# A change to a kernel

A Trainium2 kernel in raw Bass. Each change is traced through the code before it is run; then its result is given, and at the end why.

## The inputs

From the reference program:

~~~python
kernel_name = 'mk_lm_tower_d1_tok_ids1024_r4_5637e9'
~~~

The reference program's inputs, by name, type and shape:

~~~text
x: int32 [2, 1024]
L0_tok_domain_map: int32 [50257]
L0_tok_emb_table: float32 [50257, 256]
L0_tok_W_exp: float32 [8, 32, 256]
L0_tok_W_proj: float32 [8, 256, 32]
L0_attn_qkv_w: float32 [768, 256]
L0_attn_out_proj_w: float32 [256, 256]
L0_attn_out_gate_w: float32 [256, 256]
L0_attn_out_gate_b: float32 [256]
L0_attn_decay_param: float32 [8]
L0_attn_conv_w: float32 [256, 1, 4]
L0_attn_conv_b: float32 [256]
L0_attn_pw_w: float32 [256, 256]
L0_attn_gate_w: float32 [256, 512]
L0_attn_w1: float32 [704, 256]
L0_attn_w2: float32 [704, 256]
L0_attn_w3: float32 [256, 704]
L0_attn_norm1_w: float32 [256]
L0_attn_norm2_w: float32 [256]
L0_ffn_w1: float32 [256, 1024]
L0_ffn_b1: float32 [1024]
L0_ffn_w2: float32 [1024, 256]
L0_ffn_b2: float32 [256]
~~~

## The kernel

This version passes the check below. Parts that the changes do not touch are left out, as marked.

~~~python
import concourse.bass as bass
from concourse import mybir
from contextlib import ExitStack
B, T, D = 2, 1024, 256
N_DOM, EXP = 8, 32
NH = 8
KS = 4
INTER = 704
FF = 1024
P = 128
CH = 512
NC = B * T // CH
TT = CH // P
KD = D // P
HALO = KS - 1
UP = (INTER + P - 1) // P
INTER_TAIL = INTER - (UP - 1) * P
KF = FF // P
ROUND_256 = 1.5 * 2.0 ** 15
ROUND_4 = 1.5 * 2.0 ** 21
SEG = 0.25
V_NORM1, V_NORM2 = 0, KD
V_CONVW = 2 * KD
V_CONVB = V_CONVW + KD * KS
V_GATEB = V_CONVB + KD
V_DECAY = V_GATEB + KD
V_DOM = V_DECAY + KD
V_B1 = V_DOM + KD
V_EPS_LN = V_B1 + KF
V_EPS_RMS = V_EPS_LN + 1
V_LEFT = V_EPS_RMS + 1
V_RIGHT = V_LEFT + 1
V_MHALF = V_RIGHT + 1
NV = V_MHALF + 1
def lm_tower_kernel(nc, ids, emb, dommap, vec, ident, ones_in, headcols, b2bc, w_exp, w_proj, w_qkv, w_pw,
# ... lines 36 to 40 left out
    ALU = mybir.AluOpType
    ACT = mybir.ActivationFunctionType
    ctx = ExitStack()
    with ctx:
        def sb(name, shape, dt=fp32):
            return ctx.enter_context(nc.sbuf_tensor(name, shape, dt))
        def sem(name):
            return ctx.enter_context(nc.semaphore(name))
# ... lines 49 to 51 left out
        ones = sb("ones", [P, P])
# ... lines 53 to 61 left out
        wf2 = sb("wf2", [P, KF, D])
# ... lines 63 to 66 left out
        wf1_hi, wf1_lo = sb("wf1_hi", [P, KD, FF], fp32r), sb("wf1_lo", [P, KD, FF], fp32r)
# ... lines 68 to 74 left out
        h0_kept = sb("h0_kept", [P, TT * D])
# ... lines 76 to 82 left out
        x_hi, x_lo = sb("x_hi", [P, KD, CH], fp32r), sb("x_lo", [P, KD, CH], fp32r)
# ... lines 84 to 110 left out
        zsq = sact
        msz = sb("msz", [P, 2, TT])
        diag = sb("diag", [P, TT, P])
        h1 = sb("h1", [P, TT * D])
# ... lines 115 to 117 left out
        nn = sb("nn", [P, TT * D])
        h2 = nn[:, :].rearrange("p (m n) -> p m n", m=KD)
        ring = sb("ring", [P, 10, CH])
        xq, seg, gl, gr, dx = (ring[:, 2 * i:2 * i + 2, :] for i in range(5))
# ... lines 122 to 128 left out
        pa = [ctx.enter_context(nc.psum_tensor(f"pa{i}", [P, CH], fp32)) for i in range(4)]
        pf = [ctx.enter_context(nc.psum_tensor(f"pf{i}", [P, CH], fp32)) for i in range(4)]
# ... lines 131 to 155 left out
        msz_ok = sem("msz_ok")
# ... lines 157 to 189 left out
        h1_ok = sem("h1_ok")
# ... lines 191 to 200 left out
        attn_ok = sem("attn_ok")
# ... lines 202 to 209 left out
        act3_ok = sem("act3_ok")
        sact_ok = sem("sact_ok")
        nT_ps = sem("nT_ps")
        nT_hi_ok = sem("nT_hi_ok")
# ... lines 214 to 224 left out
        yT_ps = sem("yT_ps")
# ... lines 226 to 238 left out
        mixed_ok = sem("mixed_ok")
# ... lines 240 to 244 left out
        nT_lo_ok = sem("nT_lo_ok")
        hid_ps = sem("hid_ps")
        xq_ok = sem("xq_ok")
        hq_ok = sem("hq_ok")
        out_ps = sem("out_ps")
# ... lines 250 to 254 left out
        def col(j, n=1):
            return vecs[:, j:j + n]
        def col4(j):
            return vecs[:, j:j + 1].broadcast_to([P, TT])
        def flat(w):
            return w[:, :, :].rearrange("p k n -> p (k n)")
        def as32(x):
            return x.bitcast(fp32)
        def wait_prev(eng, s, n, c):
            if not isinstance(c, int):
                eng.wait_ge(s, c * n)
            elif c > 0:
                eng.wait_ge(s, c * n)
        def up_bank(j):
            return 2 * ((j + 1) % 2)
# ... lines 270 to 307 left out
            def inverse_root(dst, src, done):
                nc.gpsimd.tensor_tensor(dst, src, col4(V_MHALF), ALU.pow).then_inc(done, 1)
# ... lines 310 to 322 left out
            def key_value(c):
                for m in range(KD):
                    pool.wait_ge(kk_ok, 2 * c + m + 1)
                    pool.wait_ge(vv_ok, 2 * c + m + 1)
                    nc.gpsimd.tensor_tensor(kv[:, m, :], kk[:, m, :], vv[:, m, :], ALU.mult).then_inc(kv_ok, 1)
            def z_norm(c):
                pool.wait_ge(msz_ok, c + 1)
                wait_prev(pool, diag_ok, TT, c)
                inverse_root(msz[:, 1, :], msz[:, 0, :], rz_ok)
            def ln2(c):
                pool.wait_ge(mv2_ok, 3 * c + 3)
                wait_prev(pool, nn_ok, TT, c)
                inverse_root(rs2[:, :], mv2[:, :, 2], rstd2_ok)
            def slope(c, g):
                pool.wait_ge(gelu_ok, 2 * KF * c + 2 * g + 2)
                nc.gpsimd.tensor_tensor(gr[:, g % 2, :], gr[:, g % 2, :], gl[:, g % 2, :], ALU.subtract).then_inc(dg_ok, 1)
                pool.wait_ge(dg_ok, KF * c + g + 1)
                pool.wait_ge(dx_ok, KF * c + g + 1)
                nc.gpsimd.tensor_tensor(dx[:, g % 2, :], dx[:, g % 2, :], gr[:, g % 2, :], ALU.mult).then_inc(dxg_ok, 1)
# ... lines 342 to 371 left out
        def _(act):
            def copy_psum(dst, src, done, scale=1.0):
                nc.scalar.activation(dst, src, ACT.Copy, scale=scale).then_inc(done, 1)
            def token_in(c):
                wait_prev(act, glma_ok, 2, c)
                for m in range(KD):
                    act.wait_ge(baseT_ps, 2 * c + m + 1)
                    copy_psum(baseT[:, m, :], pa[m][:, :], baseT_ok)
                act.wait_ge(dom_ps, c + 1)
                copy_psum(dom_rows[:, :], pa[2][:, :], dom_rows_ok)
            def rms_scale(c):
                act.wait_ge(rms1_ok, c + 1)
                for t in range(TT):
                    act.wait_ge(y_ok, TT * c + t + 1)
                    nc.scalar.activation(hn[:, t * D:(t + 1) * D], y[:, t * D:(t + 1) * D], ACT.Copy, scale=rs1[:, 3, t:t + 1]
                                         ).then_inc(hn_ok, 1)
            def norm_in(c):
                act.wait_ge(halo_in, c + 1)
                wait_prev(act, lma_ok, 2, c)
                for m in range(KD):
                    act.wait_ge(hnT_ps, 2 * c + m + 1)
                    nc.scalar.activation(x_hi[:, m, :], pa[m][:, :], ACT.Copy, scale=col(V_NORM1 + m)).then_inc(hn_hi_ok, 1)
                    nc.scalar.activation(hnT[:, m, HALO:], pa[m][:, :], ACT.Copy, scale=col(V_NORM1 + m)).then_inc(hnT_ok, 1)
            def keys_in(c):
                wait_prev(act, gomv_ok, 2, c)
                for m in range(KD):
                    act.wait_ge(k_ps, 2 * c + m + 1)
                    nc.scalar.activation(kneg[:, m, :], pa[2 + m][:, :], ACT.Relu, scale=-1.0).then_inc(kneg_ok, 1)
                for m in range(KD):
                    act.wait_ge(kneg_ok, 2 * c + m + 1)
                    nc.scalar.activation(kneg[:, m, :], kneg[:, m, :], ACT.Exp, scale=-1.0).then_inc(kexp_ok, 1)
            def values_queries_in(c):
                for m in range(KD):
                    act.wait_ge(v_ps, 2 * c + m + 1)
                    copy_psum(vv[:, m, :], pa[m][:, :], vv_ok)
                for m in range(KD):
                    act.wait_ge(q_ps, 2 * c + m + 1)
                    nc.scalar.activation(qneg[:, m, :], pa[2 + m][:, :], ACT.Relu, scale=-1.0).then_inc(qneg_ok, 1)
                for m in range(KD):
                    act.wait_ge(qneg_ok, 2 * c + m + 1)
                    nc.scalar.activation(qneg[:, m, :], qneg[:, m, :], ACT.Exp, scale=-1.0).then_inc(qexp_ok, 1)
            def conv_tanh(c):
                for m in range(KD):
                    act.wait_ge(conv_step, 2 * KS * c + KD * (KS - 1) + m + 1)
                    nc.scalar.activation(conv[:, m, :], conv2[:, m, :], ACT.Tanh, scale=0.5).then_inc(tconv_ok, 1)
            def keep_h0(c):
                wait_prev(act, h1_ok, 2, c)
                act.wait_ge(h0_ok, 2 * c + 2)
                nc.scalar.activation(h0_kept[:, :], h0[:, :], ACT.Copy).then_inc(kept_ok, 1)
            def local_out(c):
                for m in range(KD):
                    act.wait_ge(local_ps, 2 * c + m + 1)
                    copy_psum(local[:, m, :], pa[m][:, :], local_ok, scale=0.5)
            def widen(c):
                act.wait_ge(rden_ok, c + 1)
                act.wait_ge(state_out, 2 * c + 1)
                nc.scalar.activation(rden_wide[:, :, :].rearrange("p m n -> p (m n)").rearrange("p (h e) -> p h e", e=D // NH),
                                     dens[:, 1, :].unsqueeze(2).broadcast_to([P, TT * NH, D // NH]), ACT.Copy
                                     ).then_inc(wide_ok, 1)
            def gate_tanh(c):
                for m in range(KD):
                    act.wait_ge(gate_ps, 2 * c + m + 1)
                    nc.scalar.activation(gate[:, m, :], pa[m][:, :], ACT.Tanh, scale=0.5, bias=half_gateb[:, m:m + 1]
                                         ).then_inc(gate_ok, 1)
            def attn_out(c):
                for m in range(KD):
                    act.wait_ge(attn_ps, 2 * c + m + 1)
                    copy_psum(attn[:, m, :], pa[2 + m][:, :], attn_ok)
            def mix_tanh(c):
                for m in range(KD):
                    act.wait_ge(mix_ps, 2 * c + m + 1)
                    nc.scalar.activation(gmix[:, m, :], pa[m][:, :], ACT.Tanh, scale=0.5).then_inc(gmix_ok, 1)
            def z_square(c):
                for m in range(KD):
                    act.wait_ge(z_ok, 2 * c + m + 1)
                    nc.scalar.activation(zsq[:, m, :], z[:, m, :], ACT.Square).then_inc(zsq_ok, 1)
                act.wait_ge(ms_ps, c + 1)
                nc.scalar.activation(msz[:, 0, :], pf[3][:, 0:TT], ACT.Identity, scale=1.0 / D, bias=col(V_EPS_RMS)).then_inc(msz_ok, 1)
            def z_split(c):
                for m in range(KD):
                    act.wait_ge(h2_ok, 2 * c + m + 1)
                    nc.scalar.activation(x_hi[:, m, :], h2[:, m, :], ACT.Copy).then_inc(h2_hi_ok, 1)
            def up_silu(c, j):
                act.wait_ge(up_ps, UP * c + j + 1)
                if j >= 2:
                    act.wait_ge(act3_ok, UP * c + j - 1)
                w = P if j < UP - 1 else INTER_TAIL
                nc.scalar.activation(sact[0:w, j % 2, :], pf[up_bank(j)][0:w, :], ACT.Silu).then_inc(sact_ok, 1)
            def n_in(c):
                for m in range(KD):
                    act.wait_ge(nT_ps, 2 * c + m + 1)
                    copy_psum(x_hi[:, m, :], pf[2 + m][:, :], nT_hi_ok)
            def gelu_ends(c, g):
                act.wait_ge(seg_ok, KF * c + g + 1)
                if g >= 2:
                    act.wait_ge(yq_ok, KF * c + g - 1)
                else:
                    wait_prev(act, yq_ok, KF, c)
                nc.scalar.activation(gl[:, g % 2, :], seg[:, g % 2, :], ACT.Gelu, bias=col(V_LEFT)).then_inc(gelu_ok, 1)
                nc.scalar.activation(gr[:, g % 2, :], seg[:, g % 2, :], ACT.Gelu, bias=col(V_RIGHT)).then_inc(gelu_ok, 1)
            act.wait_ge(ld_vec, 16)
            nc.scalar.activation(decay[:, :], col(V_DECAY, KD), ACT.Sigmoid).then_inc(decay_sig, 1)
            nc.scalar.activation(half_gateb[:, :], col(V_GATEB, KD), ACT.Copy, scale=0.5).then_inc(half_ok, 1)
            act.wait_ge(ld_qkv, 16)
            nc.scalar.activation(flat(wqkv_hi), stage_qkv, ACT.Copy).then_inc(qkv_hi_ok, 1)
            token_in(0)
            act.wait_ge(ld_f1, 16)
            nc.scalar.activation(flat(wf1_hi), stage_f1, ACT.Copy).then_inc(f1_hi_ok, 1)
            rms_scale(0)
            keep_h0(0)
# ... lines 482 to 495 left out
            with act.Fori(1, NC) as c:
                f = c - 1
                token_in(c)
                for j in range(4):
                    up_silu(f, j)
                rms_scale(c)
                for j in range(4, UP):
                    up_silu(f, j)
                norm_in(c)
                conv_tanh(c)
                keys_in(c)
# ... lines 507 to 511 left out
                gelu_ends(f, 0)
                gelu_ends(f, 1)
                gelu_ends(f, 2)
                gelu_ends(f, 3)
                gate_tanh(c)
                gelu_ends(f, 4)
                gelu_ends(f, 5)
                attn_out(c)
                gelu_ends(f, 6)
                gelu_ends(f, 7)
                mix_tanh(c)
                z_square(c)
                z_split(c)
            last = NC - 1
            for j in range(UP):
                up_silu(last, j)
# ... lines 528 to 531 left out
        def _(dve):
            def doms(c):
                dve.wait_ge(got, 32 * TT * (c + 1))
                wait_prev(dve, dom_ps, 1, c)
                nc.vector.tensor_copy(dom_cols[:, :, :], dom_now[:, :].unsqueeze(2).broadcast_to([P, TT, P])
                                      ).then_inc(dom_cols_ok, 1)
            def mask(c):
                dve.wait_ge(dom_rows_ok, c + 1)
                for m in range(KD):
                    dve.wait_ge(exp_ps, 2 * c + m + 1)
                    nc.vector.scalar_tensor_tensor(masked[:, m, :], dom_rows[:, :], col(V_DOM + m), pa[m][:, :],
                                                   ALU.is_equal, ALU.mult).then_inc(masked_ok, 1)
            def moments(bn, mv, c, stats, part, done):
                dve.wait_ge(stats, (TT + 1) * (c + 1))
                nc.vector.tensor_tensor(mv[:, :, 3], bn[:, :, 1], bn[:, :, 4], ALU.subtract).then_inc(part, 1)
                nc.vector.tensor_tensor(mv[:, :, 0], bn[:, :, 1], bn[:, :, 4], ALU.add).then_inc(part, 1)
                nc.vector.tensor_tensor(mv[:, :, 1], bn[:, :, 2], bn[:, :, 5], ALU.add).then_inc(part, 1)
                dve.wait_ge(part, 4 * c + 1)
                nc.vector.scalar_tensor_tensor(mv[:, :, 3], mv[:, :, 3], 0.25, mv[:, :, 3], ALU.mult, ALU.mult).then_inc(part, 1)
# ... lines 551 to 571 left out
            def token_norm(c):
                wait_prev(dve, yT_ps, 2, c)
                wait_prev(dve, hn_ok, TT, c)
                dve.wait_ge(rstd1_ok, c + 1)
                for t in range(TT):
                    nc.vector.tensor_scalar(y[:, t * D:(t + 1) * D], h0[:, t * D:(t + 1) * D], mv1[:, t, 0:1], rs1[:, 0, t:t + 1],
                                            ALU.subtract, ALU.mult).then_inc(y_ok, 1)
            def norm_split(c):
                for m in range(KD):
                    dve.wait_ge(hn_hi_ok, 2 * c + m + 1)
                    dve.wait_ge(hnT_ok, 2 * c + m + 1)
                    nc.vector.tensor_tensor(x_lo[:, m, :], hnT[:, m, HALO:], as32(x_hi[:, m, :]), ALU.subtract).then_inc(hn_lo_ok, 1)
# ... lines 584 to 596 left out
            def conv_silu(c):
                for m in range(KD):
                    dve.wait_ge(tconv_ok, 2 * c + m + 1)
                    nc.vector.scalar_tensor_tensor(sconv[:, m, :], conv[:, m, :], 1.0, conv2[:, m, :], ALU.add, ALU.mult
                                                   ).then_inc(sconv_ok, 1)
            def keys(c):
                for m in range(KD):
                    dve.wait_ge(kexp_ok, 2 * c + m + 1)
                    nc.vector.scalar_tensor_tensor(kk[:, m, :], pa[2 + m][:, :], 1.0, kneg[:, m, :],
                                                   ALU.add, ALU.max).then_inc(kk_ok, 1)
                nc.vector.tensor_copy(state[:, :], states[:, bass.ds(c, 1), :].rearrange("p a s -> p (a s)")).then_inc(state_in, 1)
                dve.wait_ge(state_in, c + 1)
            def queries(c):
                for m in range(KD):
                    dve.wait_ge(qexp_ok, 2 * c + m + 1)
                    nc.vector.scalar_tensor_tensor(qq[:, m, :], pa[2 + m][:, :], 1.0, qneg[:, m, :],
                                                   ALU.add, ALU.max).then_inc(qq_ok, 1)
            def scans(c, run, src, m, s):
                nc.vector.tensor_tensor_scan(run[:, m, :], decay[:, m:m + 1].broadcast_to([P, CH]), src[:, m, :],
                                             state[:, s:s + 1], ALU.mult, ALU.add).then_inc(scan_ok, 1)
            def key_scans(c):
                for m in range(KD):
                    dve.wait_ge(kk_ok, 2 * c + m + 1)
                    scans(c, ks_run, kk, m, m)
            def query_keys(c):
                for m in range(KD):
                    dve.wait_ge(qq_ok, 2 * c + m + 1)
                    dve.wait_ge(scan_ok, 4 * c + m + 1)
                    nc.vector.tensor_tensor(qks[:, m, :], qq[:, m, :], ks_run[:, m, :], ALU.mult).then_inc(qks_ok, 1)
                nc.vector.tensor_copy(states[:, bass.ds(c + B, 1), 0:KD].rearrange("p a s -> p (a s)"), ks_run[:, :, CH - 1]
                                      ).then_inc(state_out, 1)
            def value_scans(c):
                for m in range(KD):
                    dve.wait_ge(kv_ok, 2 * c + m + 1)
                    scans(c, kv_run, kv, m, KD + m)
                for m in range(KD):
                    dve.wait_ge(scan_ok, 4 * c + KD + m + 1)
                    nc.vector.tensor_tensor(o[:, m, :], qq[:, m, :], kv_run[:, m, :], ALU.mult).then_inc(onum_ok, 1)
                nc.vector.tensor_copy(states[:, bass.ds(c + B, 1), KD:2 * KD].rearrange("p a s -> p (a s)"), kv_run[:, :, CH - 1]
                                      ).then_inc(state_out, 1)
            def denominators(c):
                dve.wait_ge(den_ps, c + 1)
                nc.vector.tensor_scalar(dens[:, 0, :], pa[2][:, 0:TT * NH], 1e-6, None, ALU.max).then_inc(den_ok, 1)
                dve.wait_ge(den_ok, c + 1)
                nc.vector.reciprocal(dens[:, 1, :], dens[:, 0, :]).then_inc(rden_ok, 1)
            def normalise(c):
                for m in range(KD):
                    dve.wait_ge(rdenT_ps, 2 * c + m + 1)
                    dve.wait_ge(onum_ok, 2 * c + m + 1)
                    nc.vector.tensor_tensor(o[:, m, :], o[:, m, :], pa[2 + m][:, :], ALU.mult).then_inc(o_ok, 1)
                for m in range(KD):
                    dve.wait_ge(o_ok, 2 * c + m + 1)
                    nc.vector.tensor_tensor(o2[:, m, :], o[:, m, :], vv[:, m, :], ALU.subtract).then_inc(omv_ok, 1)
            def gated(c):
                for m in range(KD):
                    dve.wait_ge(gate_ok, 2 * c + m + 1)
                    dve.wait_ge(omv_ok, 2 * c + m + 1)
                    nc.vector.scalar_tensor_tensor(gate[:, m, :], gate[:, m, :], 1.0, o2[:, m, :], ALU.add, ALU.mult
                                                   ).then_inc(gomv_ok, 1)
                for m in range(KD):
                    dve.wait_ge(gomv_ok, 2 * c + m + 1)
                    nc.vector.scalar_tensor_tensor(o2[:, m, :], gate[:, m, :], 0.5, vv[:, m, :], ALU.mult, ALU.add
                                                   ).then_inc(o2_ok, 1)
            def local_less_attn(c):
                for m in range(KD):
                    dve.wait_ge(attn_ok, 2 * c + m + 1)
                    nc.vector.tensor_tensor(mixed[:, m, :], local[:, m, :], attn[:, m, :], ALU.subtract).then_inc(lma_ok, 1)
            def mix(c):
                for m in range(KD):
                    dve.wait_ge(yT_ps, 2 * c + m + 1)
                    nc.vector.tensor_tensor(z[:, m, :], pa[2 + m][:, :], attn[:, m, :], ALU.add).then_inc(mixed_ok, 1)
                for m in range(KD):
                    dve.wait_ge(gmix_ok, 2 * c + m + 1)
                    dve.wait_ge(lma_ok, 2 * c + m + 1)
                    nc.vector.scalar_tensor_tensor(mixed[:, m, :], gmix[:, m, :], 1.0, mixed[:, m, :], ALU.add, ALU.mult
                                                   ).then_inc(glma_ok, 1)
                for m in range(KD):
                    dve.wait_ge(glma_ok, 2 * c + m + 1)
                    dve.wait_ge(mixed_ok, 2 * c + m + 1)
                    nc.vector.scalar_tensor_tensor(z[:, m, :], mixed[:, m, :], 0.5, z[:, m, :], ALU.mult, ALU.add
                                                   ).then_inc(z_ok, 1)
            def z_diagonal(c):
                dve.wait_ge(rz_ok, c + 1)
                for t in range(TT):
                    nc.vector.tensor_scalar(diag[:, t, :], idents[:, :], msz[:, 1, t:t + 1], None, ALU.mult).then_inc(diag_ok, 1)
            def z_norm(c):
                dve.wait_ge(rz_ps, c + 1)
                wait_prev(dve, nT_ps, 2, c)
                for m in range(KD):
                    nc.vector.scalar_tensor_tensor(h2[:, m, :], z[:, m, :], col(V_NORM2 + m), pf[2][:, :],
                                                   ALU.mult, ALU.mult).then_inc(h2_ok, 1)
            def z_split(c):
                for m in range(KD):
                    dve.wait_ge(h2_hi_ok, 2 * c + m + 1)
                    nc.vector.tensor_tensor(x_lo[:, m, :], h2[:, m, :], as32(x_hi[:, m, :]), ALU.subtract).then_inc(h2_lo_ok, 1)
            def up_gate(c, j):
                w = P if j < UP - 1 else INTER_TAIL
                dve.wait_ge(sact_ok, UP * c + j + 1)
                nc.vector.tensor_tensor(act3[0:w, j, :], pf[up_bank(j) + 1][0:w, :], sact[0:w, j % 2, :], ALU.mult
                                        ).then_inc(act3_ok, 1)
            def residual_norm(c):
                wait_prev(dve, stored, 16, c)
                for i in range(2):
                    cut = slice(2 * i * D, 2 * (i + 1) * D)
                    dve.wait_ge(ffn_ps, 2 * c + i + 1)
                    nc.vector.tensor_tensor(h1[:, cut], pf[i][:, :], h0_kept[:, cut], ALU.add).then_inc(h1_ok, 1)
                dve.wait_ge(h1_ok, 2 * c + 2)
                nc.vector.tensor_copy(seen[:, 1:2], h1[:, 0:1]).then_inc(bn2_ok, 1)
                for t in range(TT):
                    nc.vector.bn_stats(bn2[:, t, :], h1[:, t * D:(t + 1) * D]).then_inc(bn2_ok, 1)
                moments(bn2, mv2, c, bn2_ok, part2_ok, mv2_ok)
            def ln2(c):
                dve.wait_ge(rstd2_ok, c + 1)
                for t in range(TT):
                    nc.vector.tensor_scalar(nn[:, t * D:(t + 1) * D], h1[:, t * D:(t + 1) * D], mv2[:, t, 0:1],
                                            rs2[:, t:t + 1], ALU.subtract, ALU.mult).then_inc(nn_ok, 1)
            def n_split(c):
                for m in range(KD):
                    dve.wait_ge(nT_hi_ok, 2 * c + m + 1)
                    nc.vector.tensor_tensor(x_lo[:, m, :], pf[2 + m][:, :], as32(x_hi[:, m, :]), ALU.subtract).then_inc(nT_lo_ok, 1)
            def segment(c, g):
                dve.wait_ge(hid_ps, KF * c + g + 1)
                if g >= 2:
                    dve.wait_ge(dx_ok, KF * c + g - 1)
                else:
                    wait_prev(dve, fino_ok, 2, c)
                nc.vector.tensor_scalar(xq[:, g % 2, :], pf[g % 4][:, :], col(V_B1 + g), ROUND_256, ALU.add, ALU.add
                                        ).then_inc(xq_ok, 1)
                dve.wait_ge(xq_ok, KF * c + g + 1)
                if g >= 2:
                    dve.wait_ge(gelu_ok, 2 * KF * c + 2 * (g - 1))
                else:
                    wait_prev(dve, gelu_ok, 2 * KF, c)
                nc.vector.tensor_scalar(seg[:, g % 2, :], xq[:, g % 2, :], -(ROUND_256 + SEG / 2), ROUND_4, ALU.add, ALU.add
                                        ).then_inc(seg_ok, 1)
                dve.wait_ge(seg_ok, KF * c + g + 1)
                if g >= 2:
                    dve.wait_ge(hq_ok, KF * c + g - 1)
                else:
                    wait_prev(dve, hq_ok, KF, c)
                nc.vector.scalar_tensor_tensor(dx[:, g % 2, :], seg[:, g % 2, :], ROUND_256 - ROUND_4, xq[:, g % 2, :],
                                               ALU.add, ALU.subtract).then_inc(dx_ok, 1)
            def interpolate(c, g):
                dve.wait_ge(dxg_ok, KF * c + g + 1)
                nc.vector.scalar_tensor_tensor(dx[:, g % 2, :], dx[:, g % 2, :], -1.0 / SEG, gl[:, g % 2, :],
                                               ALU.mult, ALU.add).then_inc(yq_ok, 1)
                dve.wait_ge(yq_ok, KF * c + g + 1)
                nc.vector.tensor_scalar(hq[:, g, :], dx[:, g % 2, :], ROUND_256, ROUND_256, ALU.add, ALU.subtract
                                        ).then_inc(hq_ok, 1)
            def final(c, i):
                cut = slice(2 * i * D, 2 * (i + 1) * D)
                dve.wait_ge(out_ps, 2 * c + i + 1)
                dve.wait_ge(dx_ok, KF * c + KF)
                nc.vector.tensor_tensor(fin[:, cut], pf[i][:, :], b2_sb[:, :], ALU.add).then_inc(fin_ok, 1)
                dve.wait_ge(fin_ok, 2 * c + i + 1)
                nc.vector.tensor_scalar(fin[:, cut], fin[:, cut], ROUND_256, ROUND_256, ALU.add, ALU.subtract
                                        ).then_inc(finq_ok, 1)
                dve.wait_ge(finq_ok, 2 * c + i + 1)
                nc.vector.tensor_tensor(fin_o[:, cut], fin[:, cut], h1[:, cut], ALU.add).then_inc(fino_ok, 1)
            dve.wait_ge(ld_tok, 48)
            nc.vector.tensor_copy(ident16[:, :], idents[:, :]).then_inc(ident16_ok, 1)
# ... lines 758 to 775 left out
            dve.wait_ge(up_hi_ok, 1)
            nc.vector.tensor_tensor(flat(wup_lo), stage_up, as32(flat(wup_hi)), ALU.subtract).then_inc(up_lo_ok, 1)
            normalise(0)
            gated(0)
            local_less_attn(0)
            mix(0)
            z_diagonal(0)
            z_norm(0)
            z_split(0)
            dve.wait_ge(ld_f2, 32)
            with dve.Fori(1, NC) as c:
# ... lines 787 to 811 left out
                normalise(c)
                interpolate(f, 0)
                segment(f, 2)
                interpolate(f, 1)
                segment(f, 3)
                interpolate(f, 2)
                segment(f, 4)
                gated(c)
                interpolate(f, 3)
                segment(f, 5)
                interpolate(f, 4)
                segment(f, 6)
                local_less_attn(c)
                interpolate(f, 5)
                segment(f, 7)
                interpolate(f, 6)
                interpolate(f, 7)
                mix(c)
                z_diagonal(c)
                final(f, 0)
                z_norm(c)
                z_split(c)
                final(f, 1)
            last = NC - 1
            for j in range(UP):
                up_gate(last, j)
# ... lines 838 to 848 left out
        def _(pe):
            def product(ps, w, m, x, kt, done):
                for k in range(kt):
                    mm = nc.tensor.matmul(ps[:, :], w[:, k, m * P:(m + 1) * P], x[:, k, :], start=(k == 0), stop=(k == kt - 1))
                mm.then_inc(done, 1)
            def split_product(ps, w_hi, w_lo, col0, width=P):
                parts = ((w_lo, x_hi), (w_hi, x_lo), (w_hi, x_hi))
                for i, (w, x) in enumerate(parts):
                    for k in range(KD):
                        mm = nc.tensor.matmul(ps[0:width, :], w[:, k, col0:col0 + width], x[:, k, :],
                                              start=(i == 0 and k == 0), stop=(i == 2 and k == KD - 1))
                return mm
            def transposed(ps, x, m, done):
                for t in range(TT):
                    tr = nc.tensor.transpose(ps[:, t * P:(t + 1) * P], x[:, t * D + m * P:t * D + (m + 1) * P], idents[:, :])
                tr.then_inc(done, 1)
            def token_in(c):
                pe.wait_ge(got, 32 * TT * (c + 1))
                wait_prev(pe, gmix_ok, 2, c)
                for m in range(KD):
                    transposed(pa[m], base, m, baseT_ps)
                pe.wait_ge(dom_cols_ok, c + 1)
                wait_prev(pe, mixed_ok, 2, c)
                for t in range(TT):
                    mm = nc.tensor.matmul(pa[2][:, t * P:(t + 1) * P], dom_cols[:, t, :], ident16[:, :], start=True, stop=True)
                mm.then_inc(dom_ps, 1)
            def expand(c):
                pe.wait_ge(baseT_ok, 2 * c + 2)
                for m in range(KD):
                    product(pa[m], wexp, m, baseT, KD, exp_ps)
            def correct(c):
                pe.wait_ge(masked_ok, 2 * c + 2)
                for t in range(TT):
                    for k in range(KD):
                        mm = nc.tensor.matmul(pa[t // 2][:, (t % 2) * D:(t % 2 + 1) * D], masked[:, k, t * P:(t + 1) * P],
                                              wproj[:, k, :], start=(k == 0), stop=(k == KD - 1))
                    if t % 2:
                        mm.then_inc(corr_ps, 1)
            def norm_in(c):
                pe.wait_ge(hn_ok, TT * c + TT)
                for m in range(KD):
                    transposed(pa[m], hn, m, hnT_ps)
            def heads_in(c):
                pe.wait_ge(hn_lo_ok, 2 * c + 2)
                pe.wait_ge(hn_hi_ok, 2 * c + 2)
                pe.wait_ge(dom_rows_ok, c + 1)
                for m in range(KD):
                    split_product(pa[2 + m], wqkv_hi, wqkv_lo, (KD + m) * P).then_inc(k_ps, 1)
                for m in range(KD):
                    split_product(pa[m], wqkv_hi, wqkv_lo, (2 * KD + m) * P).then_inc(v_ps, 1)
                for m in range(KD):
                    pe.wait_ge(kk_ok, 2 * c + m + 1)
                    split_product(pa[2 + m], wqkv_hi, wqkv_lo, m * P).then_inc(q_ps, 1)
            def local_mix(c):
                pe.wait_ge(sconv_ok, 2 * c + 2)
                for m in range(KD):
                    pe.wait_ge(vv_ok, 2 * c + m + 1)
                    product(pa[m], wpw, m, sconv, KD, local_ps)
            def head_sums(c):
                pe.wait_ge(qks_ok, 2 * c + 2)
                for t in range(TT):
                    for m in range(KD):
                        mm = nc.tensor.matmul(pa[2][:, t * NH:(t + 1) * NH], qks[:, m, t * P:(t + 1) * P], head_cols[:, m, :],
                                              start=(m == 0), stop=(m == KD - 1))
                mm.then_inc(den_ps, 1)
            def head_scales(c):
                pe.wait_ge(wide_ok, c + 1)
                wide = rden_wide[:, :, :].rearrange("p m n -> p (m n)")
                for m in range(KD):
                    transposed(pa[2 + m], wide, m, rdenT_ps)
            def out_gate(c):
                pe.wait_ge(o_ok, 2 * c + 2)
                for m in range(KD):
                    pe.wait_ge(local_ok, 2 * c + m + 1)
                    product(pa[m], wgate, m, o, KD, gate_ps)
            def out_proj(c):
                pe.wait_ge(o2_ok, 2 * c + 2)
                for m in range(KD):
                    product(pa[2 + m], wout, m, o2, KD, attn_ps)
            def mix_gate(c):
                pe.wait_ge(attn_ok, 2 * c + 2)
                for m in range(KD):
                    for k in range(2 * KD):
                        x = local if k < KD else attn
                        mm = nc.tensor.matmul(pa[m][:, :], wmix[:, k, m * P:(m + 1) * P], x[:, k % KD, :],
                                              start=(k == 0), stop=(k == 2 * KD - 1))
                    mm.then_inc(mix_ps, 1)
                for m in range(KD):
                    transposed(pa[2 + m], y, m, yT_ps)
            def z_square_sum(c):
                pe.wait_ge(zsq_ok, 2 * c + 2)
                wait_prev(pe, xq_ok, KF, c)
                for t in range(TT):
                    for k in range(KD):
                        mm = nc.tensor.matmul(pf[3][:, t:t + 1], zsq[:, k, t * P:(t + 1) * P], ones[:, 0:1],
                                              start=(k == 0), stop=(k == KD - 1))
                mm.then_inc(ms_ps, 1)
            def z_scale(c):
                pe.wait_ge(diag_ok, TT * c + TT)
                nc.tensor.matmul(pf[2][:, :], ones[:, :], diag[:, :, :].rearrange("p t n -> p (t n)"), start=True, stop=True
                                 ).then_inc(rz_ps, 1)
            def up(c, j):
                if j == 0:
                    pe.wait_ge(h2_lo_ok, 2 * c + 2)
                    pe.wait_ge(h2_hi_ok, 2 * c + 2)
                if j == 1:
                    wait_prev(pe, fin_ok, 2, c)
                if j >= 2:
                    pe.wait_ge(act3_ok, UP * c + j - 1)
                i = up_bank(j)
                split_product(pf[i], wup_hi, wup_lo, j * P)
                split_product(pf[i + 1], wup_hi, wup_lo, UP * P + j * P).then_inc(up_ps, 1)
            def down(c):
                pe.wait_ge(act3_ok, UP * c + UP)
                for t in range(TT):
                    ps = pf[t // 2]
                    c0 = (t % 2) * D
                    for j in range(UP):
                        w = P if j < UP - 1 else INTER_TAIL
                        nc.tensor.matmul(ps[:, c0:c0 + D], act3[0:w, j, t * P:(t + 1) * P], w3[0:w, j, :],
                                         start=(j == 0), stop=False)
                    for m in range(KD):
                        mm = nc.tensor.matmul(ps[:, c0 + m * P:c0 + (m + 1) * P], z[:, m, t * P:(t + 1) * P], idents[:, :],
                                              start=False, stop=(m == KD - 1))
                    if t % 2:
                        mm.then_inc(ffn_ps, 1)
            def n_in(c):
                pe.wait_ge(nn_ok, TT * c + TT)
                for m in range(KD):
                    transposed(pf[2 + m], nn, m, nT_ps)
            def hidden(c, g):
                if g == 0:
                    pe.wait_ge(nT_hi_ok, 2 * c + 2)
                    pe.wait_ge(nT_lo_ok, 2 * c + 2)
                if g >= 4:
                    pe.wait_ge(xq_ok, KF * c + g - 3)
                split_product(pf[g % 4], wf1_hi, wf1_lo, g * P).then_inc(hid_ps, 1)
            def ff_out(c, t):
                pe.wait_ge(hq_ok, KF * c + KF)
                for g in range(KF):
                    mm = nc.tensor.matmul(pf[t // 2][:, (t % 2) * D:(t % 2 + 1) * D], hq[:, g, t * P:(t + 1) * P],
                                          wf2[:, g, :], start=(g == 0), stop=(g == KF - 1))
                if t % 2:
                    mm.then_inc(out_ps, 1)
            pe.wait_ge(ld_tok, 48)
            pe.wait_ge(ident16_ok, 1)
            token_in(0)
            expand(0)
            correct(0)
            norm_in(0)
            pe.wait_ge(qkv_lo_ok, 1)
# ... lines 1000 to 1003 left out
            head_scales(0)
            out_gate(0)
            out_proj(0)
            mix_gate(0)
            z_square_sum(0)
            z_scale(0)
            pe.wait_ge(up_lo_ok, 1)
# ... lines 1011 to 1013 left out
            with pe.Fori(1, NC) as c:
                f = c - 1
                token_in(c)
                up(f, 0)
                expand(c)
                up(f, 1)
                up(f, 2)
                correct(c)
# ... lines 1022 to 1030 left out
                hidden(f, 1)
                head_scales(c)
                hidden(f, 2)
                hidden(f, 3)
                out_gate(c)
                hidden(f, 4)
                hidden(f, 5)
                out_proj(c)
                hidden(f, 6)
                hidden(f, 7)
                mix_gate(c)
                ff_out(f, 0)
                z_square_sum(c)
                ff_out(f, 1)
                z_scale(c)
                ff_out(f, 2)
                ff_out(f, 3)
            last = NC - 1
            for j in range(UP):
                up(last, j)
            down(last)
            n_in(last)
            for g in range(KF):
                hidden(last, g)
            for t in range(TT):
                ff_out(last, t)
def kernel(**inputs):
    import numpy as np
    import concourse.bacc as bacc
    from concourse.bass_utils import run_bass_kernel_spmd
    a = {k: np.ascontiguousarray(v) for k, v in inputs.items()}
    def rows(w):
        k, n = w.shape
        kt = (k + P - 1) // P
        full = np.zeros((kt * P, n), w.dtype)
        full[:k] = w
        return np.ascontiguousarray(full.reshape(kt, P, n).transpose(1, 0, 2))
    def cols(v):
        return v.reshape(-1, P).T
    f32 = np.float32
    vec = np.zeros((P, NV), f32)
    vec[:, V_NORM1:V_NORM1 + KD] = cols(a["L0_attn_norm1_w"])
    vec[:, V_NORM2:V_NORM2 + KD] = cols(a["L0_attn_norm2_w"])
    vec[:, V_CONVW:V_CONVW + KD * KS] = a["L0_attn_conv_w"].reshape(KD, P, KS).transpose(1, 0, 2).reshape(P, KD * KS)
    vec[:, V_CONVB:V_CONVB + KD] = cols(a["L0_attn_conv_b"])
    vec[:, V_GATEB:V_GATEB + KD] = cols(a["L0_attn_out_gate_b"])
    vec[:, V_DECAY:V_DECAY + KD] = cols(np.repeat(a["L0_attn_decay_param"], D // NH))
    vec[:, V_DOM:V_DOM + KD] = cols(np.arange(N_DOM * EXP) // EXP)
    vec[:, V_B1:V_B1 + KF] = cols(a["L0_ffn_b1"])
    vec[:, V_EPS_LN] = 1e-5
    vec[:, V_EPS_RMS] = 1e-6
    vec[:, V_LEFT] = -ROUND_4
    vec[:, V_RIGHT] = SEG - ROUND_4
    vec[:, V_MHALF] = -0.5
    arrays = {
        "ids": a["x"].reshape(B, T // CH, TT, P).transpose(3, 1, 0, 2).reshape(P, NC * TT),
        "emb": a["L0_tok_emb_table"],
        "dommap": a["L0_tok_domain_map"].reshape(-1, 1),
        "vec": vec,
        "ident": np.eye(P, dtype=f32),
        "ones_in": np.ones((P, P), f32),
        "headcols": rows((np.arange(D)[:, None] // (D // NH) == np.arange(NH)[None, :]).astype(f32)),
        "b2bc": np.broadcast_to(np.tile(a["L0_ffn_b2"], 2), (P, 2 * D)),
        "w_exp": rows(a["L0_tok_W_exp"].reshape(N_DOM * EXP, D).T),
        "w_proj": rows(a["L0_tok_W_proj"].transpose(0, 2, 1).reshape(N_DOM * EXP, D)),
        "w_qkv": rows(a["L0_attn_qkv_w"].T),
        "w_pw": rows(a["L0_attn_pw_w"].T),
        "w_gate": rows(a["L0_attn_out_gate_w"].T),
        "w_out": rows(a["L0_attn_out_proj_w"].T),
        "w_mix": rows(a["L0_attn_gate_w"].T),
        "w_up": np.concatenate([rows(np.pad(a[w].T, ((0, 0), (0, UP * P - INTER)))) for w in ("L0_attn_w1", "L0_attn_w2")], 2),
        "w_3": rows(a["L0_attn_w3"].T),
        "w_f1": rows(a["L0_ffn_w1"]),
        "w_f2": rows(a["L0_ffn_w2"]),
    }
    arrays = {k: np.ascontiguousarray(v) for k, v in arrays.items()}
    nc = bacc.Bacc("TRN2", target_bir_lowering=False, num_devices=1)
    args = [nc.dram_tensor(k, v.shape, mybir.dt.from_np(v.dtype), kind="ExternalInput").ap() for k, v in arrays.items()]
    out = nc.dram_tensor("out", (NC, P, TT * D), mybir.dt.float32, kind="ExternalOutput").ap()
    lm_tower_kernel(nc, *args, out)
    r = run_bass_kernel_spmd(nc, [arrays], core_ids=[0])
    got = r.results[0]["out"].reshape(T // CH, B, P, TT, D)
    return np.ascontiguousarray(got.transpose(1, 0, 3, 2, 4).reshape(B, T, D))
~~~

## The check

Each version is built for the chip and then run in the instruction-level simulator with its race detector on. The run must end, and the outputs must be finite and agree with the reference within bounds. A version can fail by a data race, a semaphore race, a deadlock, NaN or inf, wrong values, a read of memory that it has not written, or a refusal by the build. The simulator fills memory that was never written with NaN and refuses most reads of bytes that still belong to an earlier tile.

## Change 1, to the kernel above

~~~diff
--- before.py
+++ after.py
@@ -446,7 +446,7 @@
                     act.wait_ge(z_ok, 2 * c + m + 1)
                     nc.scalar.activation(zsq[:, m, :], z[:, m, :], ACT.Square).then_inc(zsq_ok, 1)
                 act.wait_ge(ms_ps, c + 1)
-                nc.scalar.activation(msz[:, 0, :], pf[3][:, 0:TT], ACT.Identity, scale=1.0 / D, bias=col(V_EPS_RMS)).then_inc(msz_ok, 1)
+                nc.scalar.activation(msz[:, 0, :], pa[2][:, 0:TT], ACT.Identity, scale=1.0 / D, bias=col(V_EPS_RMS)).then_inc(msz_ok, 1)
             def z_split(c):
                 for m in range(KD):
                     act.wait_ge(h2_ok, 2 * c + m + 1)
@@ -460,7 +460,7 @@
             def n_in(c):
                 for m in range(KD):
                     act.wait_ge(nT_ps, 2 * c + m + 1)
-                    copy_psum(x_hi[:, m, :], pf[2 + m][:, :], nT_hi_ok)
+                    copy_psum(x_hi[:, m, :], pf[m][:, :], nT_hi_ok)
             def gelu_ends(c, g):
                 act.wait_ge(seg_ok, KF * c + g + 1)
                 if g >= 2:
@@ -496,11 +496,10 @@
             with act.Fori(1, NC) as c:
                 f = c - 1
                 token_in(c)
-                for j in range(4):
+                for j in range(5):
                     up_silu(f, j)
                 rms_scale(c)
-                for j in range(4, UP):
-                    up_silu(f, j)
+                up_silu(f, UP - 1)
                 norm_in(c)
                 conv_tanh(c)
                 keys_in(c)
@@ -512,15 +511,15 @@
                 gelu_ends(f, 0)
                 gelu_ends(f, 1)
                 gelu_ends(f, 2)
+                gate_tanh(c)
                 gelu_ends(f, 3)
-                gate_tanh(c)
                 gelu_ends(f, 4)
+                attn_out(c)
                 gelu_ends(f, 5)
-                attn_out(c)
                 gelu_ends(f, 6)
-                gelu_ends(f, 7)
                 mix_tanh(c)
                 z_square(c)
+                gelu_ends(f, 7)
                 z_split(c)
             last = NC - 1
             for j in range(UP):
@@ -661,10 +660,12 @@
                 for m in range(KD):
                     dve.wait_ge(attn_ok, 2 * c + m + 1)
                     nc.vector.tensor_tensor(mixed[:, m, :], local[:, m, :], attn[:, m, :], ALU.subtract).then_inc(lma_ok, 1)
-            def mix(c):
-                for m in range(KD):
+            def y_plus_attn(c):
+                for m in range(KD):
+                    dve.wait_ge(attn_ok, 2 * c + m + 1)
                     dve.wait_ge(yT_ps, 2 * c + m + 1)
                     nc.vector.tensor_tensor(z[:, m, :], pa[2 + m][:, :], attn[:, m, :], ALU.add).then_inc(mixed_ok, 1)
+            def mix(c):
                 for m in range(KD):
                     dve.wait_ge(gmix_ok, 2 * c + m + 1)
                     dve.wait_ge(lma_ok, 2 * c + m + 1)
@@ -683,7 +684,7 @@
                 dve.wait_ge(rz_ps, c + 1)
                 wait_prev(dve, nT_ps, 2, c)
                 for m in range(KD):
-                    nc.vector.scalar_tensor_tensor(h2[:, m, :], z[:, m, :], col(V_NORM2 + m), pf[2][:, :],
+                    nc.vector.scalar_tensor_tensor(h2[:, m, :], z[:, m, :], col(V_NORM2 + m), pa[3][:, :],
                                                    ALU.mult, ALU.mult).then_inc(h2_ok, 1)
             def z_split(c):
                 for m in range(KD):
@@ -699,7 +700,7 @@
                 for i in range(2):
                     cut = slice(2 * i * D, 2 * (i + 1) * D)
                     dve.wait_ge(ffn_ps, 2 * c + i + 1)
-                    nc.vector.tensor_tensor(h1[:, cut], pf[i][:, :], h0_kept[:, cut], ALU.add).then_inc(h1_ok, 1)
+                    nc.vector.tensor_tensor(h1[:, cut], pf[2 + i][:, :], h0_kept[:, cut], ALU.add).then_inc(h1_ok, 1)
                 dve.wait_ge(h1_ok, 2 * c + 2)
                 nc.vector.tensor_copy(seen[:, 1:2], h1[:, 0:1]).then_inc(bn2_ok, 1)
                 for t in range(TT):
@@ -713,14 +714,14 @@
             def n_split(c):
                 for m in range(KD):
                     dve.wait_ge(nT_hi_ok, 2 * c + m + 1)
-                    nc.vector.tensor_tensor(x_lo[:, m, :], pf[2 + m][:, :], as32(x_hi[:, m, :]), ALU.subtract).then_inc(nT_lo_ok, 1)
+                    nc.vector.tensor_tensor(x_lo[:, m, :], pf[m][:, :], as32(x_hi[:, m, :]), ALU.subtract).then_inc(nT_lo_ok, 1)
             def segment(c, g):
                 dve.wait_ge(hid_ps, KF * c + g + 1)
                 if g >= 2:
                     dve.wait_ge(dx_ok, KF * c + g - 1)
                 else:
                     wait_prev(dve, fino_ok, 2, c)
-                nc.vector.tensor_scalar(xq[:, g % 2, :], pf[g % 4][:, :], col(V_B1 + g), ROUND_256, ALU.add, ALU.add
+                nc.vector.tensor_scalar(xq[:, g % 2, :], pf[2 + g % 2][:, :], col(V_B1 + g), ROUND_256, ALU.add, ALU.add
                                         ).then_inc(xq_ok, 1)
                 dve.wait_ge(xq_ok, KF * c + g + 1)
                 if g >= 2:
@@ -778,6 +779,7 @@
             normalise(0)
             gated(0)
             local_less_attn(0)
+            y_plus_attn(0)
             mix(0)
             z_diagonal(0)
             z_norm(0)
@@ -812,25 +814,26 @@
                 normalise(c)
                 interpolate(f, 0)
                 segment(f, 2)
+                gated(c)
                 interpolate(f, 1)
                 segment(f, 3)
                 interpolate(f, 2)
                 segment(f, 4)
-                gated(c)
+                local_less_attn(c)
+                y_plus_attn(c)
                 interpolate(f, 3)
                 segment(f, 5)
                 interpolate(f, 4)
                 segment(f, 6)
-                local_less_attn(c)
+                mix(c)
                 interpolate(f, 5)
                 segment(f, 7)
+                z_diagonal(c)
                 interpolate(f, 6)
-                interpolate(f, 7)
-                mix(c)
-                z_diagonal(c)
-                final(f, 0)
                 z_norm(c)
                 z_split(c)
+                interpolate(f, 7)
+                final(f, 0)
                 final(f, 1)
             last = NC - 1
             for j in range(UP):
@@ -867,8 +870,9 @@
                 wait_prev(pe, gmix_ok, 2, c)
                 for m in range(KD):
                     transposed(pa[m], base, m, baseT_ps)
+            def domains(c):
                 pe.wait_ge(dom_cols_ok, c + 1)
-                wait_prev(pe, mixed_ok, 2, c)
+                wait_prev(pe, msz_ok, 1, c)
                 for t in range(TT):
                     mm = nc.tensor.matmul(pa[2][:, t * P:(t + 1) * P], dom_cols[:, t, :], ident16[:, :], start=True, stop=True)
                 mm.then_inc(dom_ps, 1)
@@ -925,6 +929,10 @@
                 pe.wait_ge(o2_ok, 2 * c + 2)
                 for m in range(KD):
                     product(pa[2 + m], wout, m, o2, KD, attn_ps)
+            def y_back(c):
+                for m in range(KD):
+                    pe.wait_ge(attn_ok, 2 * c + m + 1)
+                    transposed(pa[2 + m], y, m, yT_ps)
             def mix_gate(c):
                 pe.wait_ge(attn_ok, 2 * c + 2)
                 for m in range(KD):
@@ -933,24 +941,22 @@
                         mm = nc.tensor.matmul(pa[m][:, :], wmix[:, k, m * P:(m + 1) * P], x[:, k % KD, :],
                                               start=(k == 0), stop=(k == 2 * KD - 1))
                     mm.then_inc(mix_ps, 1)
-                for m in range(KD):
-                    transposed(pa[2 + m], y, m, yT_ps)
             def z_square_sum(c):
                 pe.wait_ge(zsq_ok, 2 * c + 2)
-                wait_prev(pe, xq_ok, KF, c)
                 for t in range(TT):
                     for k in range(KD):
-                        mm = nc.tensor.matmul(pf[3][:, t:t + 1], zsq[:, k, t * P:(t + 1) * P], ones[:, 0:1],
+                        mm = nc.tensor.matmul(pa[2][:, t:t + 1], zsq[:, k, t * P:(t + 1) * P], ones[:, 0:1],
                                               start=(k == 0), stop=(k == KD - 1))
                 mm.then_inc(ms_ps, 1)
             def z_scale(c):
                 pe.wait_ge(diag_ok, TT * c + TT)
-                nc.tensor.matmul(pf[2][:, :], ones[:, :], diag[:, :, :].rearrange("p t n -> p (t n)"), start=True, stop=True
+                nc.tensor.matmul(pa[3][:, :], ones[:, :], diag[:, :, :].rearrange("p t n -> p (t n)"), start=True, stop=True
                                  ).then_inc(rz_ps, 1)
             def up(c, j):
                 if j == 0:
                     pe.wait_ge(h2_lo_ok, 2 * c + 2)
                     pe.wait_ge(h2_hi_ok, 2 * c + 2)
+                    wait_prev(pe, xq_ok, KF, c)
                 if j == 1:
                     wait_prev(pe, fin_ok, 2, c)
                 if j >= 2:
@@ -959,12 +965,13 @@
                 split_product(pf[i], wup_hi, wup_lo, j * P)
                 split_product(pf[i + 1], wup_hi, wup_lo, UP * P + j * P).then_inc(up_ps, 1)
             def down(c):
-                pe.wait_ge(act3_ok, UP * c + UP)
-                for t in range(TT):
-                    ps = pf[t // 2]
+                for t in range(TT):
+                    ps = pf[2 + t // 2]
                     c0 = (t % 2) * D
                     for j in range(UP):
                         w = P if j < UP - 1 else INTER_TAIL
+                        if t == 0 and j >= UP - 2:
+                            pe.wait_ge(act3_ok, UP * c + j + 1)
                         nc.tensor.matmul(ps[:, c0:c0 + D], act3[0:w, j, t * P:(t + 1) * P], w3[0:w, j, :],
                                          start=(j == 0), stop=False)
                     for m in range(KD):
@@ -975,24 +982,25 @@
             def n_in(c):
                 pe.wait_ge(nn_ok, TT * c + TT)
                 for m in range(KD):
-                    transposed(pf[2 + m], nn, m, nT_ps)
+                    transposed(pf[m], nn, m, nT_ps)
             def hidden(c, g):
                 if g == 0:
                     pe.wait_ge(nT_hi_ok, 2 * c + 2)
                     pe.wait_ge(nT_lo_ok, 2 * c + 2)
-                if g >= 4:
-                    pe.wait_ge(xq_ok, KF * c + g - 3)
-                split_product(pf[g % 4], wf1_hi, wf1_lo, g * P).then_inc(hid_ps, 1)
-            def ff_out(c, t):
-                pe.wait_ge(hq_ok, KF * c + KF)
-                for g in range(KF):
+                if g >= 2:
+                    pe.wait_ge(xq_ok, KF * c + g - 1)
+                split_product(pf[2 + g % 2], wf1_hi, wf1_lo, g * P).then_inc(hid_ps, 1)
+            def ff_out(c, g):
+                pe.wait_ge(hq_ok, KF * c + g + 1)
+                for t in range(TT):
                     mm = nc.tensor.matmul(pf[t // 2][:, (t % 2) * D:(t % 2 + 1) * D], hq[:, g, t * P:(t + 1) * P],
-                                          wf2[:, g, :], start=(g == 0), stop=(g == KF - 1))
-                if t % 2:
-                    mm.then_inc(out_ps, 1)
+                                          wf2[:, g, :], start=(g == 0 and t % 2 == 0), stop=(g == KF - 1 and t % 2 == 1))
+                    if g == KF - 1 and t % 2:
+                        mm.then_inc(out_ps, 1)
             pe.wait_ge(ld_tok, 48)
             pe.wait_ge(ident16_ok, 1)
             token_in(0)
+            domains(0)
             expand(0)
             correct(0)
             norm_in(0)
@@ -1004,6 +1012,7 @@
             head_scales(0)
             out_gate(0)
             out_proj(0)
+            y_back(0)
             mix_gate(0)
             z_square_sum(0)
             z_scale(0)
@@ -1015,6 +1024,7 @@
                 f = c - 1
                 token_in(c)
                 up(f, 0)
+                domains(c)
                 expand(c)
                 up(f, 1)
                 up(f, 2)
@@ -1031,29 +1041,36 @@
                 hidden(f, 1)
                 head_scales(c)
                 hidden(f, 2)
+                out_gate(c)
+                ff_out(f, 0)
                 hidden(f, 3)
-                out_gate(c)
+                out_proj(c)
+                ff_out(f, 1)
                 hidden(f, 4)
+                y_back(c)
+                ff_out(f, 2)
+                mix_gate(c)
                 hidden(f, 5)
-                out_proj(c)
+                ff_out(f, 3)
                 hidden(f, 6)
+                z_square_sum(c)
+                ff_out(f, 4)
                 hidden(f, 7)
-                mix_gate(c)
-                ff_out(f, 0)
-                z_square_sum(c)
-                ff_out(f, 1)
                 z_scale(c)
-                ff_out(f, 2)
-                ff_out(f, 3)
+                ff_out(f, 5)
+                ff_out(f, 6)
+                ff_out(f, 7)
             last = NC - 1
             for j in range(UP):
                 up(last, j)
             down(last)
             n_in(last)
+            hidden(last, 0)
+            hidden(last, 1)
             for g in range(KF):
-                hidden(last, g)
-            for t in range(TT):
-                ff_out(last, t)
+                if g + 2 < KF:
+                    hidden(last, g + 2)
+                ff_out(last, g)
 def kernel(**inputs):
     import numpy as np
     import concourse.bacc as bacc
~~~

### Trace

1. Hunks in order.
 - ACT `z_square` reads the mean square from `pa[2]`, not `pf[3]`. ACT `n_in` reads `pf[m]`, not `pf[2 + m]`.
 - ACT loop: `up_silu(f, 4)` moves ahead of `rms_scale(c)`. `gate_tanh`, `attn_out` and `z_square` move earlier among the `gelu_ends`.
 - DVE: `mix` splits into `y_plus_attn` and `mix`. `z_norm` reads `pa[3]`, `residual_norm` reads `pf[2 + i]`, `n_split` reads `pf[m]`, and `segment` reads `pf[2 + g % 2]`. The loop order changes.
 - PE: `domains` splits from `token_in` and waits `msz_ok`. `y_back` splits from `mix_gate`. `z_square_sum` writes `pa[2]` and `z_scale` writes `pa[3]`. `up(c, 0)` gains an `xq_ok` wait.
 - PE: `down` writes `pf[2]`/`pf[3]`, with its `act3_ok` wait moved inside. `n_in` writes `pf[m]`. `hidden` uses two banks. `ff_out` goes by g with new start flags. Loop and tail orders change.

2. `pa[2]` and `pa[3]`. Is the y transpose consumed before `z_square_sum` overwrites `pa[2]`? The PE waits `zsq_ok >= 2c+2`. ACT squares only after `z_ok`, and each `z_ok` instruction waits `mixed_ok >= 2c+m+1`, which marks the reads of `pa[2 + m]`. That closes `pa[2]`, and `pa[3]` with it, since `z_scale` comes later. The next write of `pa[2]` is `domains(c)` with `wait_prev(pe, msz_ok, 1, c)`, which covers ACT's read. `pa[3]` is next written by `heads_in(c)`, whose `hn_lo_ok >= 2c+2` comes from DVE work after `z_norm(c-1)` has been waited on through `h2_ok`, ACT's split and DVE's `h2_hi_ok` wait. This holds.

3. `y_back`: `attn_ok >= 2c+m+1` marks ACT's read of `pa[2 + m]`, so the transpose may overwrite it. `y_plus_attn` waits both `attn_ok` and `yT_ps`. Its write of z comes after `down(f)` has read the old z, because DVE waited `ffn_ps` in `residual_norm(f)`.

4. `ff_out` flags. For g=0, t=0 starts in `pf[0]` and clears the bank's bits. t=1 has start False on columns 256..511 with clear bits, so it overwrites. t=2 and t=3 do the same in `pf[1]`. For g=1..7 everything adds. The Trainium skill's PSUM page allows this idiom for disjoint columns. Between g=0 and g=7 the `hidden` products touch only `pf[2]`/`pf[3]`, and the other interleaved work touches `pa`. The values are right. `n_in` data in `pf[0]`/`pf[1]` has been read by then, through the `nT_hi_ok` and `nT_lo_ok` waits of `hidden(f, 0)`.

5. `hidden` on two banks: g=2 waits `xq_ok >= 8c+1`, which is segment 0, the reader of `pf[2]`. g=7 waits `8c+6`, which is segment 5, the reader of `pf[3]`. `up(f+1, 0)` on `pf[2]`/`pf[3]` waits `xq_ok` for all eight. `up(·, 1)` on `pf[0]`/`pf[1]` waits `fin_ok`. These close.

6. Is there a deadlock in the new loop order?
 - PE `ff_out(f,1)` needs `interpolate(f,1)`, which is behind `gated(c)`, which needs `out_gate`, already issued.
 - Segment 4 needs `hidden(f,4)`, issued after `ff_out(f,1)`. `y_plus_attn` needs `y_back`, after `hidden(f,4)`.
 - `ff_out(f,3)` needs interpolate 3, ahead of segments 5 and 6 on DVE apart from segment 5's own later position. `mix` needs `gmix_ok`, after `gelu_ends(f,6)`, which needs segment 6 and `yq_ok` of 4; both precede `mix`.
 - `z_square_sum` then frees ACT for `gelu_ends(f,7)`. Segment 7 needs `hidden(f,7)`, behind `z_square_sum` and `ff_out(f,4)`, whose interpolate precedes `mix`. `z_norm` needs `z_scale`, after `z_diagonal`.
 No cycle shows in the printed programs. The Pool engine's own order is left out.

7. `z_split(c)` on ACT overwrites `x_hi` while `hidden(f,7)` reads it? It waits `h2_ok`, from `z_norm`, which waits `rz_ps`. `z_scale` follows `hidden(f,7)` in the PE queue, and matmuls complete in order. Closed.

8. `down` and its banks. `up_bank(j) = 2 * ((j + 1) % 2)` gives j=0,2,4 → `pf[2]`/`pf[3]` and j=1,3,5 → `pf[0]`/`pf[1]`. The last users of `pf[2]`/`pf[3]` are thus `up_silu(c, 4)`, reading `pf[2]` on ACT, and `up_gate(c, 4)`, reading `pf[3]` on DVE. `down` for t=0 now starts with
 `ps = pf[2 + t // 2]` = `pf[2]`, j=0, `start=(j == 0)`,
 and `if t == 0 and j >= UP - 2: pe.wait_ge(act3_ok, UP * c + j + 1)` fires only at j=4. So the matmuls j=0..3 into `pf[2]` are issued ahead of any wait inside `down`. What orders them after `up_silu(c, 4)`?

9. The tail, c = last = 3, is fully printed on the PE: `for j in range(UP): up(last, j)` and then `down(last)`. The last wait before `down` is that of `up(3, 5)`: `pe.wait_ge(act3_ok, UP * c + j - 1)` = 18+4 = 22, meaning `up_gate(3, 0..3)` are done. `up_gate(3, 3)` needed `sact_ok >= 22`, so `up_silu(3, 3)` is done. `up_silu(3, 4)` waits `up_ps >= 23` and `act3_ok >= 21`, and its completion raises `sact_ok` to 23. Only `up_gate(3, 4)` sees that, and it raises `act3_ok` to 23. The PE asks for 23 first at t=0, j=4, after four matmuls have already written `pf[2]`.

10. Does `up(3, 5)` order it indirectly? It writes `pf[0]`/`pf[1]` and waits only 22. It spends time, but nothing is signalled from ACT's read to the PE. Hence the ACT read of `pf[2]` by `up_silu(3, 4)` and the PE write by `down(3)` t=0, j=0 are unordered. This is also a same-bank ACT read against a TensorE write, which the skill's PSUM page names as a collision when they coincide. The t=2 writes to `pf[3]` come after the waits for 23 and 24, so that bank is safe.

11. In the loop, the place of `down(f)` is in left-out lines. `norm_in(c)` waits `hn_ok`, which ACT now raises after `up_silu(f, 4)`. If that precedes `down(f)` the pair is ordered there. The tail has no such `rms_scale` or `norm_in` between, so the protection is absent.

12. The remaining `down` chain: j=4 waits `act3_ok` 23 and j=5 waits 24, so the `act3` slices 4 and 5 are written before use. Slices 0..3 are covered by 22. `n_in` writes `pf[0]`/`pf[1]` after `nn_ok`, which follows `ffn_ps` and so `act3_ok` 24, covering the readers of `up(·, 5)`. `hidden(·, 0)` on `pf[2]` follows `residual_norm`'s reads through `nn_ok` and the nT waits. The tail's `hidden(last, g + 2)` and `ff_out(last, g)` have satisfiable waits.

13. Weighing: banks, flags and loop order otherwise close. One fault remains and sits in printed lines: in the tail, `down(last)` overwrites `pf[2]` with no ordering against `up_silu(last, 4)`. In practice `up(last, 5)` likely outlasts the ACT read, so the values may be right, but a detector of missing order should report it. The forecast is a data race on `pf[2]`.

Verdict before the run: it fails with a data race (chance of passing: 10 in 100).

### Result

The version failed with a data race.

~~~text
PsumBankConflict: PSUM bank conflict (core 0): Activation READ(pf2) and the earlier PE WRITE(pf2) both use PSUM bank 6, partitions 0-31, and nothing orders them: the earlier instruction is PE instruction #1136 and engine Activation is only synchronized with PE instructions through #1120.
Prior Instruction I-2254 :  PE Matmult out=[dt.float32@pf2_set:[[512, 128], [1, 256]]] in=[dt.float32@w3_set+768:[[1536, 128], [1, 256]], dt.float32@hq_set+1536:[[4096, 128], [1, 128]]] start_tensor_calc=False stop_tensor_calc=False tile_size=(128, 128) tile_position=(0, 0) 
Current Instruction I-761 : ACT Activation wait:S[act3_ok]>=21 out=[dt.float32@sact_set:[[1024, 128], [1, 512]]] in=[dt.float32@pf2_set:[[512, 128], [1, 512]], 0, 1, 0] func=ActivationFunctionType.Silu  update:S[sact_ok]++1
~~~

## Trying a fix

Steps 8 to 10 found it: PE #1136 is `down(3)`, t=0, j=3 (offsets 768 and 1536), while I-761, waiting `act3_ok` 21, is `up_silu(3, 4)` on `pf2`. A `sact_ok` wait for 23 ahead of `down`'s first matmul supplies the missing order.

~~~diff
--- before.py
+++ after.py
@@ -966,4 +966,5 @@
                 split_product(pf[i + 1], wup_hi, wup_lo, UP * P + j * P).then_inc(up_ps, 1)
             def down(c):
+                pe.wait_ge(sact_ok, UP * c + UP - 1)
                 for t in range(TT):
                     ps = pf[2 + t // 2]
~~~

The fifth `sact_ok` increment of a chunk marks ACT's read of `pf[2]`, so `down` cannot touch that bank earlier. Reads of `pf[3]` stay covered by `act3_ok` 24 before t=2. The wait adds no new cycle, since `down` already needs 24 at j=5, which implies it. `sact_ok` comes from ACT alone, so its later increments are ordered. The remaining risk is a second fault hidden so far, likely in left-out loop lines. Chance of passing: 86 in 100.

The patched version passed the check.

The run confirms that a `sact_ok` wait for `UP * c + UP - 1` ends the reported conflict and shows no second fault; the patched version was not run on a chip. It cures the fault with a real order. What it gives up is the start of `down`'s first four matmuls before `up_silu(c, 4)` has read the bank; those matmuls can still precede `up_gate(c, 4)`. The loop's use of the wait was not tested alone.

## Why change 1 failed

The rule is on the Trainium skill's PSUM page: a TensorE write and a ScalarE read of one bank and quadrant need ordering, since the hardware does not arbitrate. Before the change `pe.wait_ge(act3_ok, UP * c + UP)` stood ahead of every write in `down`. A chip is exposed too: an overlap raises an error, and the reader mostly gets wrong data. Whether `up(3, 5)` outlasts the Silu on a chip was not tested.

The trace in hindsight. Steps 8 to 10 decided it: they found the unguarded writes, and the failing run reported that pair.

Step 8 is false where it says the new wait "fires only at j=4". With UP = 6 the test `j >= UP - 2` holds at j = 4 and j = 5, asking for 23 and 24 in the tail; step 12 has this right. The finding is unaffected.

Step 11 rested on the left-out place of `down(f)` in the loop and stayed conditional; step 6 left the Pool order open. The patched version ended its run, so the Pool order brings no deadlock. It does not settle step 11, because its wait stands in the loop as well; the failing run, whose reported pair lies in the tail, had gone through the loop's own trips without a report. Step 13 supposed that `up(last, 5)` likely outlasts the ACT read; the message does not bear this out, since it names the PE write as the earlier of the two.

To carry over. When a product moves to other PSUM banks, or its wait is split or delayed, find the last access to each bank it writes by every other engine and check that a wait, direct or through a chain, orders that access before the first write, in the tail as well as in the loop.
